# A change to a kernel

A Trainium2 kernel in raw Bass. Each change is traced through the code before it is run; then its result is given, and at the end why.

## The inputs

From the reference program:

~~~python
kernel_name = 'mk_hybrid_d1_jaxref_r8_677da6'
~~~

The reference program's inputs, by name, type and shape:

~~~text
L0_attn_a_x: float32 [4, 512, 256]
L0_attn_a_wq: float32 [256, 256]
L0_attn_a_wk: float32 [256, 256]
L0_attn_a_wv: float32 [256, 256]
L0_attn_a_wo: float32 [256, 256]
L0_attn_a_fq1_w: float32 [16, 16]
L0_attn_a_fq1_b: float32 [16]
L0_attn_a_fq2_w: float32 [16, 16]
L0_attn_a_fq2_b: float32 [16]
L0_attn_a_fk1_w: float32 [16, 16]
L0_attn_a_fk1_b: float32 [16]
L0_attn_a_fk2_w: float32 [16, 16]
L0_attn_a_fk2_b: float32 [16]
L0_attn_a_norm_w: float32 [16]
L0_attn_b_qkv_w: float32 [768, 256]
L0_attn_b_qkv_b: float32 [768]
L0_attn_b_out_w: float32 [256, 256]
L0_attn_b_out_b: float32 [256]
L0_ffn_gate_w: float32 [8, 256]
L0_ffn_expert_gate: float32 [8, 176, 256]
L0_ffn_expert_up: float32 [8, 176, 256]
L0_ffn_expert_down: float32 [8, 256, 176]
L0_ffn_shared_gate: float32 [352, 256]
L0_ffn_shared_up: float32 [352, 256]
L0_ffn_shared_down: float32 [256, 352]
~~~

## The kernel

This version passes the check below. Parts that the changes do not touch are left out, as marked.

~~~python
from contextlib import ExitStack
import numpy as np
import concourse.bass as bass
from concourse import mybir
ALU = mybir.AluOpType
ACT = mybir.ActivationFunctionType
AX_X = mybir.AxisListType.X
F32 = mybir.dt.float32
F32R = mybir.dt.float32r
BF16 = mybir.dt.bfloat16
U32 = mybir.dt.uint32
P = 128
B, L, D = 4, 512, 256
T = L // P
KD = D // P
H = 16
DK = D // H
EPS = 1e-5
E, I, ISH = 8, 176, 352
LEAD = 32
FP = LEAD + ISH + E * I
FT = FP // P
SHARED = LEAD + ISH
SHARED_TILES = SHARED // P
CH = FP // 2
TS = 5
NEG = -1e30
C_ID, C_TRI, C_BD, C_EVEN, C_ODD, C_IOTA, C_HALF, C_ONE, C_DIAG, C_EMB, C_END = 0, 128, 256, 384, 385, 386, 394, 410, 411, 443, 955
V_Q1, V_Q2, V_K1, V_K2, V_NW, V_BQ, V_BK, V_END = 0, 1, 2, 3, 4, 5, 7, 9
SHIFT = 3 * DK
NT = H // 2
NJ = 6
QUERY_JOBS = (((0, 3, 0),), ((1, 3, 0),), ((0, 2, 0), (0, 0, 384)), ((1, 2, 0), (1, 0, 384)), ((0, 1, 0),), ((1, 1, 0),))
KEY_JOBS = (((0, 0, 0),), ((1, 0, 0),), ((0, 3, 0), (0, 1, 128)), ((1, 3, 0), (1, 1, 128)), ((0, 2, 0),), ((1, 2, 0),))
def slot(y):
    return min(y, 4), (y == 5) * 2 * P, 4 * P if y < 4 else 2 * P
def diagonals(jobs, by_key):
    return [c if by_key else c + t * P for _, t, c in jobs]
def ring_jobs():
    phases = {}
    for tau in range(-3, NT + 1):
# ... lines 42 to 46 left out
        if tau + 3 < NT:
            jobs += [("stack", tau + 3, op) for op in range(2)]
        if tau >= 2 and tau % 2 == 0:
            jobs.append(("outputs", tau // 2 - 1))
        phases[tau] = jobs
    return phases
RING = ring_jobs()
RING_AT = {job: i for i, job in enumerate(j for tau in sorted(RING) for j in RING[tau])}
NR = len(RING_AT)
def build(nc, x_in, wqk, wv_t, wo_t, fmap, vecs, qkv_t, out_t, rows_b, gu_t, down_t, consts, sel_in, out):
    ctx = ExitStack()
    with ctx:
        def sb(name, shape, dt=F32):
            return ctx.enter_context(nc.sbuf_tensor(name, shape, dt))
        def sem(name):
            return ctx.enter_context(nc.semaphore(name))
        w_feat = sb("w_feat", [P, 2, 4, KD, D], F32R)
        w_v = sb("w_v", [P, 2, KD, D], F32R)
        w_o = sb("w_o", [P, 2, KD, D], F32R)
        w_qkv = sb("w_qkv", [P, 2, KD, 3 * D], F32R)
        w_out = sb("w_out", [P, 2, KD, D], F32R)
# ... lines 68 to 75 left out
        ident16 = sb("ident16", [P, P], BF16)
        neg16 = sb("neg16", [P, P], BF16)
        sel16 = sb("sel16", [32, FP - SHARED], BF16)
        vec = sb("vec", [P, V_END])
        rowb = sb("rowb", [P, 2, D])
        xin = sb("xin", [P, T, D])
        x = sb("x", [P, T, D])
        xn = sb("xn", [P, T, D])
        xt = sb("xt", [P, 2, KD, L], F32R)
        qk = sb("qk", [P, 4, L])
        ks = sb("ks", [P, 2, KD, L], F32R)
        qs = sb("qs", [P, 2, KD, 2, L], F32R)
        hs = qs[:, :, :, :, :].rearrange("p a b c l -> p (a b c) l")
        vp = sb("vp", [P, T, H // 2, 4, DK])
        work = sb("work", [P, 5, L])
        kvm = sb("kvm", [P, 3, D])
        ktok = xn
        sq = work[:, 4, 0:D]
        scale = work[:, 4, D:2 * D]
        on = xn[:, :, :].rearrange("p a l -> p (a l)").rearrange("p (k l) -> p k l", k=KD)
        wqk_raw = x[:, :, :].rearrange("p (w h) i -> p w h i", w=2)
        bd = work[:, 4, :].rearrange("p (w n) -> p w n", w=4)
        sel_a, sel_n = 1024, FP - SHARED
        sel_raw = (xin[0:32, :, :].rearrange("p a l -> p (a l)"), kvm[0:32, :, :].rearrange("p a l -> p (a l)")[:, 0:sel_n - sel_a])
        st6 = sb("st6", [P, T, 6])
        mv = sb("mv", [P, T, 2])
        ve = sb("ve", [P, H])
        rstd = sb("rstd", [P, T])
        sc16 = sb("sc16", [P, 2, H])
        mx = sb("mx", [P, 2, T])
        stack = qs[:, :, :, :, :].rearrange("p a b c l -> p (a b) c l")[:, 0:3]
        spread = qs[:, 1, 1, 1, 0:19 * DK]
        probs = work
        raw = xin[:, :, :].rearrange("p (a t) l -> p a (t l)", a=2)
        shifts = kvm[:, :, :].rearrange("p a l -> p (a l)")[:, 0:L].rearrange("p (t n) -> p t n", t=T)
        kflat = kvm[:, :, :].rearrange("p a n -> p (a n)")
        def small(slot, n, dt=F32):
            a = kflat[:, slot * T * E:(slot + n) * T * E].bitcast(dt)
            return a.rearrange("p (t e) -> p t e", t=T) if n == 1 else a.rearrange("p (n t e) -> p n t e", n=n, t=T)
# ... lines 115 to 122 left out
        fm = vp[:, 0, 0, :, :]
        wflat = work[:, :, :].rearrange("p a l -> p (a l)")
        qflat = qk[:, :, :].rearrange("p a l -> p (a l)")
        xflat = xn[:, :, :].rearrange("p a l -> p (a l)")
        bank = ctx.enter_context(nc.psum_tensor("bank", [P, 8, 512], F32))
        places = [wflat[:, 0:CH], wflat[:, CH:2 * CH], qflat[:, 0:CH], qflat[:, CH:2 * CH], xflat[:, 0:CH]]
        l_cst = sem("l_cst"); l_wa = sem("l_wa"); l_x = sem("l_x")
        pieces = [(wv_t, w_v, None), (wo_t, w_o, V_NW), (out_t, w_out, None)]
        pieces = [(s.rearrange("(k p) n -> p k n", p=P), w[:, 0], w[:, 1], (KD, s.shape[1]), f) for s, w, f in pieces]
        for k in range(KD):
# ... lines 133 to 142 left out
        NPC, NPL = len(pieces), len(places)
        def wide_at(c):
            return x[:, c % 2, :]
        def v_at(t, h0, h1):
            return vp[:, t, h0 // 2:h1 // 2, 0:4:3, :]
        def staged(i):
            shape = pieces[i][3]
            n = int(np.prod(shape))
            a = places[i % NPL][:, 0:n]
            return a if len(shape) == 1 else a.rearrange("p (a n) -> p a n", a=shape[0])
        l_pc = [sem(f"l_pc{i}") for i in range(NPL)]
        w_hi = sem("w_hi")
        w_lo = sem("w_lo")
        p_bd = sem("p_bd"); p_fold = sem("p_fold"); p_fhi = sem("p_fhi"); p_flo = sem("p_flo"); p_c16 = sem("p_c16")
        s_bn = sem("s_bn"); s_ag = sem("s_ag"); s_ve = sem("s_ve"); s_rs = sem("s_rs")
        s_tok = sem("s_tok")
        s_tr = sem("s_tr")
        s_hi = sem("s_hi")
        s_lo = sem("s_lo")
        s_sc16 = sem("s_sc16")
        s_wd = sem("s_wd")
        s_bc = sem("s_bc")
        s_bcs = sem("s_bcs")
        s_on = sem("s_on")
        s_onh = sem("s_onh")
        s_onl = sem("s_onl")
        s_qm = sem("s_qm")
        s_pj = sem("s_pj")
        s_tmp = sem("s_tmp")
        s_qk = sem("s_qk")
        s_sph = sem("s_sph")
        s_spl = sem("s_spl")
        s_vp = sem("s_vp")
        s_vs = sem("s_vs")
        s_kt = sem("s_kt")
        s_ktok = sem("s_ktok")
        s_kv = sem("s_kv")
        s_kvm = sem("s_kvm")
        s_sc = sem("s_sc")
        s_st = sem("s_st")
        s_pv = sem("s_pv")
        s_sq = sem("s_sq")
        s_me = sem("s_me")
        s_op = sem("s_op")
        s_res = sem("s_res")
        s_lc = sem("s_lc")
# ... lines 189 to 217 left out
        GV = 16
# ... lines 219 to 245 left out
        def piece_in(eng, i):
            eng.wait_ge(l_pc[i % NPL], 16 * (i // NPL + 1))
        @block.gpsimd
        def _(pool):
            def fill(dst, value):
                src = iota8[:, value:value + 1].broadcast_to(dst.shape)
                return nc.gpsimd.tensor_tensor(dst, src, src, ALU.mult)
            def beside_v(value):
                to = vp[:, :, :, 1:3, :].rearrange("p t n g e -> p (t n) (g e)")
                src = iota8[:, None, value:value + 1].broadcast_to([P, T * H // 2, 2 * DK])
                nc.gpsimd.tensor_tensor(to, src, src, ALU.mult).then_inc(s_one, 1)
            with pool.Fori(0, B) as b:
                def rsqrt_ln(s):
                    pool.wait_ge(s_ve, b * 4 + (s + 1))
                    nc.gpsimd.tensor_tensor(rstd[:, 0:T], ve[:, 0:T], cst[:, C_HALF:C_HALF + T], ALU.pow).then_inc(s_rs, 1)
                rsqrt_ln(0)
                for c in range(T):
                    if c >= 2:
                        pool.wait_ge(s_wd, b * 4 + (c - 1))
                    pool.wait_ge(s_me, b * T + (c + 1))
                    nc.gpsimd.tensor_tensor(sc16[:, c % 2, :], ve[:, :], cst[:, C_HALF:C_HALF + H], ALU.pow).then_inc(s_sc16, 1)
                rsqrt_ln(1)
                pool.wait_ge(s_pv, b * 8 + 8)
                beside_v(1)
                pool.wait_ge(s_op, b * 4 + 1)
                fill(spread, 0).then_inc(s_pool, 1)
                pool.wait_ge(s_dn, b * (2 * FT) + FT)
                fill(kflat[:, 0:L], 0).then_inc(s_pool, 1)
                pool.wait_ge(s_pool, b * 6 + 2)
                for even_odd in range(2):
# ... lines 276 to 278 left out
                    nc.gpsimd.tensor_tensor(spread[:, c:c + 2 * DK].rearrange("p (g d) -> p g d", g=2), diag2, diag2,
                                            ALU.mult).then_inc(s_pool, 1)
                    c = (9 + 2 + 4 * even_odd) * DK
                    nc.gpsimd.tensor_tensor(spread[:, c:c + DK], diag, diag, ALU.mult).then_inc(s_pool, 1)
                rsqrt_ln(2)
                pool.wait_ge(s_tok, b * (4 * TS) + 12)
# ... lines 285 to 291 left out
        def _(act):
            act.wait_ge(l_wa, 48)
            for w in range(4):
                act.wait_ge(p_fold, w + 1)
                nc.scalar.copy(w_feat[:, 0, w, :, :], bank[:, w, :].rearrange("p (k n) -> p k n", k=KD)).then_inc(p_fhi, 1)
            for i, (_, hi, _, _, factor) in enumerate(pieces):
                piece_in(act, i)
                if factor is None:
                    nc.scalar.copy(hi, staged(i)).then_inc(w_hi, 1)
                else:
                    nc.scalar.activation(hi, staged(i), ACT.Copy, scale=vec[:, factor:factor + 1]).then_inc(w_hi, 1)
            with act.Fori(0, B) as b:
                def split_hi(i):
                    for k in range(KD):
                        act.wait_ge(s_tr, b * (2 * TS) + (2 * i + k + 1))
                        nc.scalar.copy(xt[:, 0, k, :], bank[:, k, :]).then_inc(s_hi, 1)
                def split_qk_hi(n, half, is_q):
                    act.wait_ge(s_qk, b * 8 + n)
                    if not is_q:
                        nc.scalar.copy(ks[:, 0, half, :], qk[:, half, :]).then_inc(s_sph, 1)
                    else:
                        for odd in range(2):
                            nc.scalar.activation(qs[:, 0, half, odd, :], qk[:, 2 + half, :], ACT.Copy,
                                                 scale=cst[:, C_EVEN + odd:C_EVEN + odd + 1]).then_inc(s_sph, 1)
                def widen(c):
                    act.wait_ge(s_sc16, b * 4 + (c + 1))
                    if c == 0:
                        act.wait_ge(s_out, b * 16 + 16)
                    if c >= 2:
                        act.wait_ge(s_bc, b * 4 + (c - 1))
                    nc.scalar.copy(wide_at(c).rearrange("p (h d) -> p h d", d=DK),
                                   sc16[:, c % 2, :, None].broadcast_to([P, H, DK])).then_inc(s_wd, 1)
                def scale_out(c):
                    act.wait_ge(s_bc, b * 4 + (c + 1))
                    if c:
                        act.wait_ge(s_on, b * 4 + c)
                    nc.scalar.copy(scale, bank[:, 4 + c % 2, D:2 * D]).then_inc(s_bcs, 1)
                def high_out(c):
                    act.wait_ge(s_on, b * 4 + (c + 1))
                    cols = slice(c * P, (c + 1) * P)
                    nc.scalar.copy(xt[:, 0, :, cols], on[:, :, cols]).then_inc(s_onh, 1)
                split_hi(0)
                for j in range(4):
                    act.wait_ge(s_pj, b * 4 + (j + 1))
                    if j >= 2:
                        act.wait_ge(s_qk, b * 8 + (j - 1))
                    nc.scalar.activation(work[:, j % 2, :], bank[:, (2 * j + 2) % 8, :], ACT.Identity,
                                         bias=vec[:, (V_K1, V_K1, V_Q1, V_Q1)[j]:(V_K1, V_K1, V_Q1, V_Q1)[j] + 1]
                                         ).then_inc(s_tmp, 1)
                    if j >= 1:
                        split_qk_hi(j, (j - 1) % 2, j - 1 >= 2)
                split_qk_hi(4, 1, True)
                for t in range(T):
                    act.wait_ge(s_vp, b * 4 + (t // 2 + 1))
                    nc.scalar.copy(v_at(t, 0, H), bank[:, 2 + t // 2, (t % 2) * D:(t % 2 + 1) * D].rearrange(
                        "p (n a e) -> p n a e", a=2, e=DK)).then_inc(s_vs, 1)
                for i in range(2):
                    act.wait_ge(s_kt, b * 2 + (i + 1))
                    nc.scalar.copy(ktok[:, :, i * P:(i + 1) * P], bank[:, 4 + i, :].rearrange("p (t n) -> p t n", t=T)
                                   ).then_inc(s_ktok, 1)
                for c in range(T):
                    act.wait_ge(s_pv, b * 8 + 2 * (c + 1))
                    if c:
                        act.wait_ge(s_qm, b * T + c)
                    nc.scalar.activation(sq, bank[:, 4 + c % 2, 0:D], ACT.Square).then_inc(s_sq, 1)
                    if c:
                        widen(c - 1)
                        scale_out(c - 1)
                        high_out(c - 1)
                widen(T - 1)
                scale_out(T - 1)
                high_out(T - 1)
                def ffn(f):
                    split_hi(1 if f == 0 else 4)
                    def high(i):
                        act.wait_ge(s_h, b * (2 * FT) + (f * FT + i + 1))
                        if i >= 3:
                            act.wait_ge(s_dn, b * (2 * FT) + (f * FT + i - 2))
                        nc.scalar.copy(hs[:, 2 * (i % 3), :], work[:, 3 + i % 2, :]).then_inc(s_hh, 1)
                    for i in range(FT):
                        act.wait_ge(s_up, b * (2 * FT) + (f * FT + i + 1))
                        if i == 0:
                            nc.scalar.copy(logits, bank[:, 4, :]).then_inc(s_lc, 1)
                        nc.scalar.activation(work[:, i % 2, :], bank[:, 4 + i % 2, :], ACT.Silu).then_inc(s_sg, 1)
                        if i >= 1:
                            high(i - 1)
                        if i == 1:
                            act.wait_ge(s_gv, b * (2 * GV) + (f * GV + 2))
                            nc.scalar.activation(gb[:, :, :], ga[:, :, :], ACT.Exp).then_inc(s_ge, 1)
                    high(FT - 1)
                ffn(0)
                split_hi(2)
                def half_high(half):
                    for op in range(2):
                        act.wait_ge(s_qk, b * 8 + (4 + 2 * half + op + 1))
                        nc.scalar.copy(ks[:, 0, op, :], qk[:, 2 * op + half, :]).then_inc(s_bh, 1)
                def raw_out(r):
                    act.wait_ge(s_pvb, b * (NT * NJ) + (2 * r + 2) * NJ)
                    if r >= 2:
                        act.wait_ge(s_tok, b * (4 * TS) + (12 + r - 1))
                    nc.scalar.copy(raw[:, r % 2, :], bank[:, 6 + r % 2, :]).then_inc(s_u, 1)
                half_high(0)
                for tau in range(NT):
                    for y in range(NJ):
                        act.wait_ge(s_k, b * (NT * NJ) + (tau * NJ + y + 1))
                        if tau:
                            act.wait_ge(s_pvb, b * (NT * NJ) + ((tau - 1) * NJ + y + 1))
                        at, c, n = slot(y)
                        nc.scalar.activation(probs[:, at, c:c + n], bank[:, 3 + y % 3, 0:n], ACT.Exp,
                                             scale=DK ** -0.5).then_inc(s_e, 1)
                        if y == 2 and tau % 2 == 0 and tau:
                            raw_out(tau // 2 - 1)
                    if tau == 0:
                        act.wait_ge(s_x, b * NR + HALF1)
                        half_high(1)
                raw_out(NT // 2 - 1)
# ... lines 408 to 410 left out
        def _(dve):
            dve.wait_ge(l_cst, 48)
            nc.vector.tensor_copy(ident16[:, :], ident).then_inc(p_c16, 1)
            nc.vector.tensor_scalar(neg16[:, :], tri, 1.0, -NEG, ALU.subtract, ALU.mult).then_inc(p_c16, 1)
            nc.vector.tensor_copy(sel16[:, 0:sel_a], sel_raw[0]).then_inc(p_c16, 1)
            nc.vector.tensor_copy(sel16[:, sel_a:sel_n], sel_raw[1]).then_inc(p_c16, 1)
            nc.vector.memset(c16[:, :, 3 * E:32], 0.0).then_inc(p_c16, 1)
            dve.wait_ge(l_wa, 48)
            for w in range(4):
                src = fm[:, w, None, :].broadcast_to([P, P // DK, DK])
                nc.vector.scalar_tensor_tensor(bd[:, w, :].rearrange("p (h d) -> p h d", d=DK), src, DK ** -0.5 if w == 0 else 1.0,
                                               bdmask.rearrange("p (h d) -> p h d", d=DK), ALU.mult, ALU.mult
                                               ).then_inc(p_bd, 1)
            nc.vector.tensor_scalar(vec[:, V_Q1:V_Q1 + 1], vec[:, V_Q1:V_Q1 + 1], DK ** -0.5, None, ALU.mult).then_inc(p_bd, 1)
            dve.wait_ge(p_bd, 4)
            nc.vector.memset(vp[:, :, :, :, :], 0.0).then_inc(s_one, 1)
# ... lines 427 to 430 left out
            for i, (_, hi, lo, _, factor) in enumerate(pieces):
# ... lines 432 to 434 left out
                else:
                    nc.vector.scalar_tensor_tensor(lo, staged(i), vec[:, factor:factor + 1], hi.bitcast(F32),
                                                   ALU.mult, ALU.subtract).then_inc(w_lo, 1)
            dve.wait_ge(w_lo, NPC)
            dve.wait_ge(p_c16, 5)
            dve.wait_ge(s_one, 1)
            with dve.Fori(0, B) as b:
                def carry(semaphore, value):
                    dve.wait_ge(semaphore, value)
                    carried[0] += 1
                    nc.vector.tensor_copy(spare[:, carried[0]:carried[0] + 1], cst[:, C_ODD:C_ODD + 1])
                carried = [-1]
                def layernorm(s, src):
                    for t in range(T):
                        nc.vector.bn_stats(st6[:, t, :], src[:, t, :]).then_inc(s_bn, 1)
                    carry(s_bn, b * 16 + (4 * s + 4))
                    for t in range(T):
                        nc.vector.bn_aggr(mv[:, t, :], st6[:, t, :]).then_inc(s_ag, 1)
                    dve.wait_ge(s_ag, b * 16 + (4 * s + 4))
                    nc.vector.tensor_scalar(ve[:, 0:T], mv[:, :, 1], EPS, None, ALU.add).then_inc(s_ve, 1)
                    dve.wait_ge(s_rs, b * 4 + (s + 1))
                    for t in range(T):
                        nc.vector.tensor_scalar(xn[:, t, :], src[:, t, :], mv[:, t, 0:1], rstd[:, t:t + 1],
                                                ALU.subtract, ALU.mult).then_inc(s_tok, 1)
                def split_lo(i):
                    for k in range(KD):
                        dve.wait_ge(s_hi, b * (2 * TS) + (2 * i + k + 1))
                        nc.vector.tensor_tensor(xt[:, 1, k, :], bank[:, k, :], xt[:, 0, k, :].bitcast(F32),
                                                ALU.subtract).then_inc(s_lo, 1)
                def split_qk_lo(n, half, is_q):
                    dve.wait_ge(s_sph, b * 6 + n)
                    if not is_q:
                        nc.vector.tensor_tensor(ks[:, 1, half, :], qk[:, half, :], ks[:, 0, half, :].bitcast(F32),
                                                ALU.subtract).then_inc(s_spl, 1)
                    else:
                        for odd in range(2):
                            nc.vector.scalar_tensor_tensor(qs[:, 1, half, odd, :], qk[:, 2 + half, :],
                                                           cst[:, C_EVEN + odd:C_EVEN + odd + 1],
                                                           qs[:, 0, half, odd, :].bitcast(F32),
                                                           ALU.mult, ALU.subtract).then_inc(s_spl, 1)
                def scaled(c):
                    dve.wait_ge(s_bcs, b * 4 + (c + 1))
                    nc.vector.tensor_tensor(on[:, :, c * P:(c + 1) * P],
                                            bank[:, 4 + c % 2, 0:D].rearrange("p (k l) -> p k l", k=KD),
                                            scale.rearrange("p (k l) -> p k l", k=KD), ALU.mult).then_inc(s_on, 1)
                def low_out(c):
                    dve.wait_ge(s_onh, b * 4 + (c + 1))
                    cols = slice(c * P, (c + 1) * P)
                    nc.vector.tensor_tensor(xt[:, 1, :, cols], on[:, :, cols], xt[:, 0, :, cols].bitcast(F32),
                                            ALU.subtract).then_inc(s_onl, 1)
                def residual(n, first, base):
                    for i in range(2):
                        nc.vector.tensor_tensor(x[:, 2 * i:2 * i + 2, :], base[:, 2 * i:2 * i + 2, :],
                                                bank[:, first + i, :].rearrange("p (t n) -> p t n", t=2),
                                                ALU.add).then_inc(s_res, 1)
                    dve.wait_ge(s_res, b * 8 + (2 * n + 2))
                dve.wait_ge(l_x, b * 16 + 16)
                layernorm(0, xin)
                split_lo(0)
                for j in range(4):
                    dve.wait_ge(s_tmp, b * 4 + (j + 1))
                    v2 = (V_K2, V_K2, V_Q2, V_Q2)[j]
                    nc.vector.scalar_tensor_tensor(qk[:, j, :], bank[:, (2 * j + 3) % 8, :], vec[:, v2:v2 + 1],
                                                   work[:, j % 2, :], ALU.add, ALU.mult).then_inc(s_qk, 1)
                for n, half, is_q in ((1, 0, False), (2, 1, False), (4, 0, True), (6, 1, True)):
                    split_qk_lo(n, half, is_q)
                def scores_out(m):
                    dve.wait_ge(s_sc, b * 8 + (m + 1))
                    if m >= 2:
                        dve.wait_ge(s_pv, b * 8 + (m - 1))
                    for i in range(2):
                        nc.vector.tensor_tensor(work[:, 2 * (m % 2) + i, :].rearrange("p (h c) -> p h c", h=4),
                                                bank[:, 2 * (m % 2) + i, :].rearrange("p (h c) -> p h c", h=4),
                                                tri[:, None, :].broadcast_to([P, 4, P]), ALU.mult).then_inc(s_st, 1)
                def states_out():
                    for i, (lo, hi) in enumerate(((0, 2), (2, 3))):
                        dve.wait_ge(s_kv, b * 2 + (i + 1))
                        n = 2 * (hi - lo)
                        nc.vector.tensor_tensor(kvm[:, lo:hi, :].rearrange("p a (h n) -> p (a h) n", n=P),
                                                bank[:, 6 + i, 0:n * P].rearrange("p (a n) -> p a n", n=P),
                                                bdmask[:, None, :].broadcast_to([P, n, P]), ALU.mult).then_inc(s_kvm, 1)
                def mean_squares(c):
                    dve.wait_ge(s_qm, b * T + (c + 1))
                    if c:
                        dve.wait_ge(s_sc16, b * 4 + c)
                    nc.vector.tensor_scalar(ve[:, :], bank[:, 6 + c % 2, 0:H], 1.0 / DK, EPS, ALU.mult, ALU.add
                                            ).then_inc(s_me, 1)
                scores_out(0)
                states_out()
                for m in range(1, 8):
                    scores_out(m)
                    if m >= 4 and m % 2 == 0:
                        mean_squares(m // 2 - 2)
                    if m >= 5 and m % 2 == 1:
                        scaled((m - 5) // 2)
                        low_out((m - 5) // 2)
                mean_squares(2)
                scaled(2)
                low_out(2)
                mean_squares(3)
                scaled(3)
                low_out(3)
                dve.wait_ge(s_op, b * 4 + 2)
                dve.wait_ge(s_out, b * 16 + 16)
                residual(0, 2, xin)
                def ffn(f):
                    i0 = 1 if f == 0 else 4
                    layernorm(1 if f == 0 else 3, x)
                    split_lo(i0)
                    g = [f * GV]
                    def step(ins, wait=True):
                        g[0] += 1
                        ins.then_inc(s_gv, 1)
                        if wait:
                            dve.wait_ge(s_gv, b * (2 * GV) + g[0])
                    def wide(a):
                        return a.broadcast_to([P, T, E])
                    def routing():
# ... lines 553 to 558 left out
                        step(nc.vector.reciprocal(gs[:, 2, :], gs[:, 1, :]))
                        step(nc.vector.tensor_tensor(ga[:, :, :], gb[:, :, :], wide(gs[:, 2, :, None]), ALU.mult), False)
                        carry(s_gv, b * (2 * GV) + g[0])
                        for t in range(T):
# ... lines 563 to 571 left out
                        for j in range(2):
                            nc.vector.tensor_tensor(gw[:, j, :], gtop[:, :, j], gs[:, 1, :], ALU.mult)
                            ins = nc.vector.tensor_tensor(geq[:, j, :, :], iota8[:, None, :].broadcast_to([P, T, E]),
                                                          wide(gidf[:, :, j:j + 1]), ALU.is_equal)
                        step(ins)
                        for j in range(2):
                            ins = nc.vector.tensor_tensor(cmb[:, j, :, :], geq[:, j, :, :], wide(gw[:, j, :, None]), ALU.mult)
                        step(ins)
                        step(nc.vector.tensor_tensor(ga[:, :, :], cmb[:, 0, :, :], cmb[:, 1, :, :], ALU.add))
# ... lines 581 to 586 left out
                    def n(i):
                        return b * (2 * FT) + (f * FT + i + 1)
                    def low(i):
                        dve.wait_ge(s_hh, n(i))
                        nc.vector.tensor_tensor(hs[:, 2 * (i % 3) + 1, :], work[:, 3 + i % 2, :],
                                                hs[:, 2 * (i % 3), :].bitcast(F32), ALU.subtract).then_inc(s_hl, 1)
                    for i in range(FT):
# ... lines 594 to 597 left out
                        if i < SHARED_TILES:
                            nc.vector.tensor_tensor(work[:, 3 + i % 2, :], bank[:, 6 + i % 2, :], work[:, i % 2, :],
                                                    ALU.mult).then_inc(s_h, 1)
                        else:
                            if i > SHARED_TILES:
                                dve.wait_ge(s_h, n(i - 1))
                            nc.vector.tensor_tensor(work[:, 2, :], bank[:, 6 + i % 2, :], work[:, i % 2, :],
                                                    ALU.mult).then_inc(s_t1, 1)
                            dve.wait_ge(s_t1, b * (2 * (FT - SHARED_TILES)) + (f * (FT - SHARED_TILES) + i - SHARED_TILES + 1))
                            nc.vector.tensor_tensor(work[:, 3 + i % 2, :], bank[:, 2 + i % 2, :], work[:, 2, :],
                                                    ALU.mult).then_inc(s_h, 1)
                        if i >= 1:
                            low(i - 1)
# ... lines 611 to 618 left out
                def half_low(half):
                    for op in range(2):
                        dve.wait_ge(s_bh, b * 4 + (2 * half + op + 1))
                        nc.vector.tensor_tensor(ks[:, 1, op, :], qk[:, 2 * op + half, :],
                                                ks[:, 0, op, :].bitcast(F32), ALU.subtract).then_inc(s_bl, 1)
                for n in range(4):
# ... lines 625 to 627 left out
                    nc.vector.scalar_tensor_tensor(qk[:, 2 * op + half, :], bank[:, 2 + n, :], vec[:, c:c + 1], emb,
                                                   ALU.add, ALU.mult).then_inc(s_qk, 1)
                    if n == 2:
                        half_low(0)
                def v_out(i):
                    dve.wait_ge(s_vp, b * 4 + (2 + i + 1))
                    for t in (2 * i, 2 * i + 1):
                        nc.vector.tensor_tensor(v_at(t, 0, H), bank[:, 6 + i, (t % 2) * D:(t % 2 + 1) * D].rearrange(
                            "p (n a e) -> p n a e", a=2, e=DK), rowb[:, 0, :].rearrange("p (n a e) -> p n a e", a=2, e=DK),
                                                ALU.add).then_inc(s_vs, 1)
                def shift_out(tau, src):
                    nc.vector.tensor_tensor(stack[:, tau % 3, 1, :], stack[:, tau % 3, 1, :].bitcast(F32), src,
                                            ALU.add).then_inc(s_xf, 1)
                def maxima(tau, n, src):
# ... lines 642 to 650 left out
                    if n == NJ - 1:
# ... lines 652 to 657 left out
                        nc.vector.scalar_tensor_tensor(at[:, :, :, SHIFT + 1].bitcast(F32R), mx[:, :, :], -1.0,
                                                       at[:, :, :, SHIFT], ALU.mult, ALU.subtract).then_inc(s_sh, 1)
                def stack_out(tau, op, src):
                    if op == 0:
                        nc.vector.tensor_scalar(stack[:, tau % 3, 0, :], src, cst[:, C_ONE:C_ONE + 1], None, ALU.add
                                                ).then_inc(s_xf, 1)
                    else:
                        nc.vector.tensor_copy(stack[:, tau % 3, 1, :], src).then_inc(s_xf, 1)
# ... lines 666 to 697 left out
                split_lo(3)
                dve.wait_ge(s_op, b * 4 + 4)
                dve.wait_ge(s_xb, b + 1)
                residual(2, 2, x)
# ... lines 702 to 704 left out
        def _(pe):
# ... lines 706 to 717 left out
            with pe.Fori(0, B) as b:
                PASSES = ((0, 0), (1, 0), (0, 1))
                def transposed(i):
                    for t in range(T):
                        pe.wait_ge(s_tok, b * (4 * TS) + (4 * i + t + 1))
                        for k in range(KD):
                            ins = nc.tensor.matmul(bank[:, k, t * P:(t + 1) * P], xn[:, t, k * P:(k + 1) * P], ident,
                                                   start=True, stop=True, is_transpose=True)
                            if t == T - 1:
                                ins.then_inc(s_tr, 1)
                def ready(i):
                    pe.wait_ge(s_lo, b * (2 * TS) + (2 * i + 2))
                def by_feature(dst, weight):
                    for n, (k, (a, c)) in enumerate((k, ac) for k in range(KD) for ac in PASSES):
                        ins = nc.tensor.matmul(dst, weight(a, k), xt[:, c, k, :], start=(n == 0), stop=(n == 3 * KD - 1))
                    return ins
                def by_token(dst, t, weight, first):
                    for n, (k, (a, c)) in enumerate((k, ac) for k in range(KD) for ac in PASSES):
                        ins = nc.tensor.matmul(dst, xt[:, a, k, t * P:(t + 1) * P], weight(c, k),
                                               start=(first and n == 0), stop=(n == 3 * KD - 1), skip_group_check=True)
                    return ins
                def two_banks(first, weight, done, before=lambda t: None):
                    for t in range(T):
                        before(t)
                        ins = by_token(bank[:, first + t // 2, (t % 2) * D:(t % 2 + 1) * D], t, weight, t % 2 == 0)
                        if t % 2:
                            ins.then_inc(done, 1)
                transposed(0)
                ready(0)
                for j in range(4):
                    half, pair = j % 2, (2, 2, 0, 0)[j]
                    for i in range(2):
                        ins = by_feature(bank[:, (2 * j + 2 + i) % 8, :],
                                         lambda a, k: w_feat[:, a, pair + i, k, half * P:(half + 1) * P])
                    ins.then_inc(s_pj, 1)
                pe.wait_ge(s_qk, b * 8 + 1)
                two_banks(2, lambda c, k: w_v[:, c, k, :], s_vp)
                for half in range(KD):
                    pe.wait_ge(s_qk, b * 8 + 2)
                    for t in range(T):
                        ins = nc.tensor.matmul(bank[:, 4 + half, t * P:(t + 1) * P], qk[:, half, t * P:(t + 1) * P],
                                               ident, start=True, stop=True, is_transpose=True)
                    ins.then_inc(s_kt, 1)
                def scores(m):
                    c = m // 2
                    if m >= 2:
                        pe.wait_ge(s_st, b * 16 + 2 * (m - 1))
                    cols = slice(c * P, (c + 1) * P)
                    for half in range(KD):
                        for n, (a, q) in enumerate(PASSES):
                            for i in range(2):
                                rows = slice(32 * (2 * (m % 2) + i), 32 * (2 * (m % 2) + i) + 32)
                                ins = nc.tensor.matmul(bank[:, 2 * (m % 2) + i, half * 2 * P:(half + 1) * 2 * P],
                                                       ks[rows, a, half, cols], qs[rows, q, half, :, cols],
                                                       start=(n == 0), stop=(n == 2))
                    ins.then_inc(s_sc, 1)
                def states():
                    pe.wait_ge(s_ktok, b * 2 + 2)
                    pe.wait_ge(s_vs, b * (2 * T) + T)
                    for n in range(1, T):
                        for half in range(KD):
                            cols = slice(half * P, (half + 1) * P)
                            at = ((n - 1) % 2) * D + half * P
                            for c in range(n):
                                ins = nc.tensor.matmul(bank[:, 6 + (n - 1) // 2, at:at + P], ktok[:, c, cols],
                                                       v_at(c, 8 * half, 8 * half + 8), start=(c == 0), stop=(c == n - 1))
                        if n >= 2:
                            ins.then_inc(s_kv, 1)
                def products(m):
                    c, o = m // 2, 4 + m // 2 % 2
                    if m % 2 == 0:
                        if c == 1:
                            pe.wait_ge(s_kvm, b * 2 + 2)
                        if c >= 2:
                            pe.wait_ge(s_on, b * 4 + (c - 1))
                        if c:
                            for half in range(KD):
                                cols = slice(half * P, (half + 1) * P)
                                nc.tensor.matmul(bank[:, o, cols], kvm[:, c - 1, cols], qk[:, 2 + half, c * P:(c + 1) * P],
                                                 start=(half == 0), stop=False, skip_group_check=True)
                    pe.wait_ge(s_st, b * 16 + 2 * (m + 1))
                    for hp in range(4):
                        half, odd = hp // 2, hp % 2
                        for i in range(2):
                            r = 2 * (m % 2) + i
                            ins = nc.tensor.matmul(bank[32 * r:32 * r + 32, o, half * P:(half + 1) * P],
                                                   vp[:, c, half * 4 + r, 2 * odd:2 * odd + 2, :],
                                                   work[:, r, hp * P:(hp + 1) * P],
                                                   start=(c == 0 and odd == 0), stop=(odd == 1), skip_group_check=True,
                                                   tile_position=(0, 32 * r))
                    ins.then_inc(s_pv, 1)
                def squares_summed(c):
                    pe.wait_ge(s_sq, b * T + (c + 1))
                    if c >= 2:
                        pe.wait_ge(s_me, b * T + (c - 1))
                    for half in range(KD):
                        ins = nc.tensor.matmul(bank[:, 6 + c % 2, half * 8:half * 8 + 8], sq[:, half * P:(half + 1) * P],
                                               bdmask[:, 0:P:DK], start=(half == 0), stop=True, skip_group_check=True)
                    ins.then_inc(s_qm, 1)
                def scales_turned(c):
                    pe.wait_ge(s_wd, b * 4 + (c + 1))
                    for half in range(KD):
                        ins = nc.tensor.matmul(bank[:, 4 + c % 2, D + half * P:D + (half + 1) * P],
                                               wide_at(c)[:, half * P:(half + 1) * P], ident,
                                               start=True, stop=True, is_transpose=True)
                    ins.then_inc(s_bc, 1)
                pe.wait_ge(s_qk, b * 8 + 4)
                pe.wait_ge(s_spl, b * 6 + 6)
                pe.wait_ge(s_one, b * 2 + 1)
                scores(0)
                states()
                scores(1)
                for m in range(8):
                    products(m)
                    if m + 2 < 8:
                        scores(m + 2)
                    if m >= 2 and m % 2 == 0:
                        squares_summed(m // 2 - 1)
                    if m >= 3 and m % 2 == 1:
                        scales_turned(m // 2 - 1)
                squares_summed(3)
                scales_turned(3)
                two_banks(2, lambda c, k: w_o[:, c, k, :], s_op, lambda t: pe.wait_ge(s_onl, b * 4 + (t + 1)))
                def ffn(f):
                    i0 = 1 if f == 0 else 4
                    transposed(i0)
                    ready(i0)
                    def n(i):
                        return b * (2 * FT) + (f * FT + i + 1)
                    def up(i):
                        cols = slice(i * P, (i + 1) * P)
                        if i >= 2:
                            pe.wait_ge(s_h, n(i - 2))
                        for g in range(2):
                            ins = by_feature(bank[:, 4 + 2 * g + i % 2, :], lambda a, k: w_gu[:, a, g, k, cols])
                        if i == SHARED_TILES:
                            pe.wait_ge(s_c16, b * 2 + (f + 1))
                            for t in range(T):
                                ins = nc.tensor.matmul(bank[0:32, 2, t * 64:(t + 1) * 64].bitcast(BF16), c16[:, t, :],
                                                       ident16[:, :], start=True, stop=True, is_transpose=True)
                            ins.then_inc(s_ctp, 1)
                            pe.wait_ge(s_ct, b * 2 + (f + 1))
                        if i >= SHARED_TILES:
                            ins = nc.tensor.matmul(bank[:, 2 + i % 2, :], sel16[:, i * P - SHARED:(i + 1) * P - SHARED], ct16, start=True, stop=True)
                        ins.then_inc(s_up, 1)
                    def down(i):
                        pe.wait_ge(s_hl, n(i))
                        s = 2 * (i % 3)
                        for t in range(T):
                            for a, c in PASSES:
                                ins = nc.tensor.matmul(bank[:, t // 2, (t % 2) * D:(t % 2 + 1) * D],
                                                       hs[:, s + a, t * P:(t + 1) * P], w_dn[:, c, i, :],
                                                       start=(i == 0 and t % 2 == 0 and a == 0 and c == 0),
                                                       stop=(i == FT - 1), skip_group_check=True)
                        ins.then_inc(s_dn, 1)
                    for i in range(FT + 2):
                        if i < FT:
                            up(i)
                        if i == 1:
                            pe.wait_ge(s_lc, b * 2 + (f + 1))
                            for t in range(T):
                                ins = nc.tensor.matmul(bank[:, 2, t * P:(t + 1) * P], logits[:, t * P:(t + 1) * P],
                                                       ident, start=True, stop=True, is_transpose=True)
                            ins.then_inc(s_lg, 1)
                        if i >= 2:
                            down(i - 2)
# ... lines 884 to 886 left out
                for n in range(4):
                    cols = slice(((2, 0)[n % 2] + n // 2) * P, ((2, 0)[n % 2] + n // 2 + 1) * P)
                    ins = by_feature(bank[:, 2 + n, :], lambda a, k: w_qkv[:, a, k, cols])
                    ins.then_inc(s_bp, 1)
                def v_projected(i):
                    for t in (2 * i, 2 * i + 1):
                        ins = by_token(bank[:, 6 + i, (t % 2) * D:(t % 2 + 1) * D], t,
                                       lambda c, k: w_qkv[:, c, k, 2 * D:3 * D], t % 2 == 0)
                    ins.then_inc(s_vp, 1)
                def masks(o, starts, by_key):
                    for i, c in enumerate(starts):
                        nc.tensor.matmul(bank[:, o, c:c + P], (ident16 if by_key else neg16)[:, :],
                                         (neg16 if by_key else ident16)[:, :], start=(i == 0), stop=False,
                                         skip_group_check=True)
                def ring(job):
                    k = RING_AT[job]
                    if k >= 3:
                        pe.wait_ge(s_xf, b * NR + (k - 2))
                    return k % 3
                def turned_shifts(tau):
                    o = ring(("shift", tau))
                    pe.wait_ge(s_sh, b * (2 * NT) + 2 * (tau + 1))
                    for t in range(T):
                        ins = nc.tensor.matmul(bank[:, o, t * P:(t + 1) * P], shifts[:, t, :], ident,
                                               start=True, stop=True, is_transpose=True)
                    ins.then_inc(s_x, 1)
                def scores_by_query(tau, n):
                    o = ring(("scores", tau, n))
                    if n == 0:
                        pe.wait_ge(s_xf, b * NR + (RING_AT["stack", tau, 1] + 1))
                    masks(o, diagonals(QUERY_JOBS[n], False), False)
                    for a, qt, c in QUERY_JOBS[n]:
                        rows = slice(64 * a, 64 * a + 64)
                        ins = nc.tensor.matmul(bank[:, o, c:c + (qt + 1) * P], stack[rows, tau % 3, 1, qt * P:(qt + 1) * P],
                                               stack[rows, tau % 3, 0, 0:(qt + 1) * P], start=False, stop=True,
                                               skip_group_check=True)
                    ins.then_inc(s_x, 1)
                def stacked(tau, op):
                    o = ring(("stack", tau, op))
                    pe.wait_ge(s_bl, b * 4 + (2 * (tau // 4) + op + 1))
                    if tau == 0 and op == 0:
                        pe.wait_ge(s_pool, b * 6 + 6)
                    rows = slice(32 * (tau % 4), 32 * (tau % 4) + 32)
                    high, low = ((1, 9), (0, 11))[op]
                    nc.tensor.matmul(bank[:, o, :], spread[rows, high * DK:high * DK + P], ks[rows, 0, op, :],
                                     start=True, stop=False)
                    nc.tensor.matmul(bank[:, o, :], spread[rows, low * DK:low * DK + P], ks[rows, 1, op, :],
                                     start=False, stop=True).then_inc(s_x, 1)
                def turned_outputs(r):
                    o = ring(("outputs", r))
                    pe.wait_ge(s_u, b * 4 + (r + 1))
                    for t in range(T):
                        ins = nc.tensor.matmul(bank[:, o, t * P:(t + 1) * P], raw[:, r % 2, t * P:(t + 1) * P], ident,
                                               start=True, stop=True, is_transpose=True)
                    ins.then_inc(s_x, 1)
# ... lines 942 to 1004 left out
def _layout(n):
    def tiled(a):
        return np.tile(a, P // DK)
# ... lines 1008 to 1019 left out
    return {
# ... lines 1021 to 1024 left out
        "fmap": np.stack([np.tile(m.T, (P // DK, 1)) for m in maps], axis=1),
# ... lines 1026 to 1034 left out
def _constants():
# ... lines 1036 to 1051 left out
    c[:, C_EMB:C_EMB + L] = np.tile(emb.T, (P // DK, 1))
    return c
def _selector():
    s = np.zeros((32, FP - SHARED), np.float32)
    for j in range(E * I):
        s[j // I:3 * E:E, j] = 1.0
    return s
def kernel(**inputs):
# ... lines 1060 to 1063 left out
    for name, a in _layout(inputs).items():
        a = np.ascontiguousarray(a)
        arrays[f"in_{name}"] = a
        args.append(nc.dram_tensor(f"in_{name}", a.shape, mybir.dt.from_np(a.dtype), kind="ExternalInput").ap())
    args.append(nc.dram_tensor("out_0", (B, L, D), F32, kind="ExternalOutput").ap())
# ... lines 1069 to 1072 left out
~~~

## The check

Each version is built for the chip and then run in the instruction-level simulator with its race detector on. The run must end, and the outputs must be finite and agree with the reference within bounds. A version can fail by a data race, a semaphore race, a deadlock, NaN or inf, wrong values, a read of memory that it has not written, or a refusal by the build. The simulator fills memory that was never written with NaN and refuses most reads of bytes that still belong to an earlier tile.

## Change 1, to the kernel above

~~~diff
--- before.py
+++ after.py
@@ -91,7 +91,6 @@
         kvm = sb("kvm", [P, 3, D])
         ktok = xn
         sq = work[:, 4, 0:D]
-        scale = work[:, 4, D:2 * D]
         on = xn[:, :, :].rearrange("p a l -> p (a l)").rearrange("p (k l) -> p k l", k=KD)
         wqk_raw = x[:, :, :].rearrange("p (w h) i -> p w h i", w=2)
         bd = work[:, 4, :].rearrange("p (w n) -> p w n", w=4)
@@ -162,7 +161,7 @@
         s_sc16 = sem("s_sc16")
         s_wd = sem("s_wd")
         s_bc = sem("s_bc")
-        s_bcs = sem("s_bcs")
+        s_oc = sem("s_oc")
         s_on = sem("s_on")
         s_onh = sem("s_onh")
         s_onl = sem("s_onl")
@@ -321,11 +320,6 @@
                         act.wait_ge(s_bc, b * 4 + (c - 1))
                     nc.scalar.copy(wide_at(c).rearrange("p (h d) -> p h d", d=DK),
                                    sc16[:, c % 2, :, None].broadcast_to([P, H, DK])).then_inc(s_wd, 1)
-                def scale_out(c):
-                    act.wait_ge(s_bc, b * 4 + (c + 1))
-                    if c:
-                        act.wait_ge(s_on, b * 4 + c)
-                    nc.scalar.copy(scale, bank[:, 4 + c % 2, D:2 * D]).then_inc(s_bcs, 1)
                 def high_out(c):
                     act.wait_ge(s_on, b * 4 + (c + 1))
                     cols = slice(c * P, (c + 1) * P)
@@ -350,16 +344,16 @@
                     nc.scalar.copy(ktok[:, :, i * P:(i + 1) * P], bank[:, 4 + i, :].rearrange("p (t n) -> p t n", t=T)
                                    ).then_inc(s_ktok, 1)
                 for c in range(T):
-                    act.wait_ge(s_pv, b * 8 + 2 * (c + 1))
+                    act.wait_ge(s_oc, b * 4 + (c + 1))
                     if c:
                         act.wait_ge(s_qm, b * T + c)
-                    nc.scalar.activation(sq, bank[:, 4 + c % 2, 0:D], ACT.Square).then_inc(s_sq, 1)
-                    if c:
+                    nc.scalar.activation(sq.rearrange("p (k l) -> p k l", k=KD), on[:, :, c * P:(c + 1) * P], ACT.Square).then_inc(s_sq, 1)
+                    if c >= 1:
                         widen(c - 1)
-                        scale_out(c - 1)
-                        high_out(c - 1)
+                    if c >= 2:
+                        high_out(c - 2)
                 widen(T - 1)
-                scale_out(T - 1)
+                high_out(T - 2)
                 high_out(T - 1)
                 def ffn(f):
                     split_hi(1 if f == 0 else 4)
@@ -472,11 +466,16 @@
                                                            cst[:, C_EVEN + odd:C_EVEN + odd + 1],
                                                            qs[:, 0, half, odd, :].bitcast(F32),
                                                            ALU.mult, ALU.subtract).then_inc(s_spl, 1)
+                def outputs_raw(c):
+                    dve.wait_ge(s_pv, b * 8 + 2 * (c + 1))
+                    nc.vector.tensor_copy(on[:, :, c * P:(c + 1) * P],
+                                          bank[:, 4 + c % 2, 0:D].rearrange("p (k l) -> p k l", k=KD)).then_inc(s_oc, 1)
                 def scaled(c):
-                    dve.wait_ge(s_bcs, b * 4 + (c + 1))
-                    nc.vector.tensor_tensor(on[:, :, c * P:(c + 1) * P],
-                                            bank[:, 4 + c % 2, 0:D].rearrange("p (k l) -> p k l", k=KD),
-                                            scale.rearrange("p (k l) -> p k l", k=KD), ALU.mult).then_inc(s_on, 1)
+                    dve.wait_ge(s_bc, b * 4 + (c + 1))
+                    dve.wait_ge(s_oc, b * 4 + (c + 1))
+                    nc.vector.tensor_tensor(on[:, :, c * P:(c + 1) * P], on[:, :, c * P:(c + 1) * P],
+                                            bank[:, 6 + c % 2, D:2 * D].rearrange("p (k l) -> p k l", k=KD), ALU.mult
+                                            ).then_inc(s_on, 1)
                 def low_out(c):
                     dve.wait_ge(s_onh, b * 4 + (c + 1))
                     cols = slice(c * P, (c + 1) * P)
@@ -523,15 +522,19 @@
                 states_out()
                 for m in range(1, 8):
                     scores_out(m)
+                    if m >= 3 and m % 2 == 1:
+                        outputs_raw((m - 3) // 2)
                     if m >= 4 and m % 2 == 0:
                         mean_squares(m // 2 - 2)
-                    if m >= 5 and m % 2 == 1:
-                        scaled((m - 5) // 2)
-                        low_out((m - 5) // 2)
+                scaled(0)
+                low_out(0)
                 mean_squares(2)
+                scaled(1)
+                outputs_raw(3)
+                mean_squares(3)
+                low_out(1)
                 scaled(2)
                 low_out(2)
-                mean_squares(3)
                 scaled(3)
                 low_out(3)
                 dve.wait_ge(s_op, b * 4 + 2)
@@ -789,7 +792,7 @@
                         if c == 1:
                             pe.wait_ge(s_kvm, b * 2 + 2)
                         if c >= 2:
-                            pe.wait_ge(s_on, b * 4 + (c - 1))
+                            pe.wait_ge(s_oc, b * 4 + (c - 1))
                         if c:
                             for half in range(KD):
                                 cols = slice(half * P, (half + 1) * P)
@@ -809,15 +812,17 @@
                 def squares_summed(c):
                     pe.wait_ge(s_sq, b * T + (c + 1))
                     if c >= 2:
-                        pe.wait_ge(s_me, b * T + (c - 1))
+                        pe.wait_ge(s_on, b * 4 + (c - 1))
                     for half in range(KD):
                         ins = nc.tensor.matmul(bank[:, 6 + c % 2, half * 8:half * 8 + 8], sq[:, half * P:(half + 1) * P],
                                                bdmask[:, 0:P:DK], start=(half == 0), stop=True, skip_group_check=True)
                     ins.then_inc(s_qm, 1)
                 def scales_turned(c):
                     pe.wait_ge(s_wd, b * 4 + (c + 1))
+                    if c >= 2:
+                        pe.wait_ge(s_on, b * 4 + (c - 1))
                     for half in range(KD):
-                        ins = nc.tensor.matmul(bank[:, 4 + c % 2, D + half * P:D + (half + 1) * P],
+                        ins = nc.tensor.matmul(bank[:, 6 + c % 2, D + half * P:D + (half + 1) * P],
                                                wide_at(c)[:, half * P:(half + 1) * P], ident,
                                                start=True, stop=True, is_transpose=True)
                     ins.then_inc(s_bc, 1)
@@ -833,11 +838,15 @@
                         scores(m + 2)
                     if m >= 2 and m % 2 == 0:
                         squares_summed(m // 2 - 1)
-                    if m >= 3 and m % 2 == 1:
-                        scales_turned(m // 2 - 1)
+                    if m >= 4 and m % 2 == 0:
+                        scales_turned(m // 2 - 2)
                 squares_summed(3)
-                scales_turned(3)
-                two_banks(2, lambda c, k: w_o[:, c, k, :], s_op, lambda t: pe.wait_ge(s_onl, b * 4 + (t + 1)))
+                scales_turned(2)
+                def before_output(t):
+                    if t == 3:
+                        scales_turned(3)
+                    pe.wait_ge(s_onl, b * 4 + (t + 1))
+                two_banks(2, lambda c, k: w_o[:, c, k, :], s_op, before_output)
                 def ffn(f):
                     i0 = 1 if f == 0 else 4
                     transposed(i0)
~~~

### Trace

1. Hunks in order.
- The name `scale` (`work[:, 4, D:2D]`) goes. Semaphore `s_bcs` becomes `s_oc`.
- ACT: `scale_out` goes. Square now waits on `s_oc` and reads `on` instead of bank 4+c%2. `high_out` moves one trip later.
- DVE: the new `outputs_raw(c)` copies bank 4+c%2 to `on` and increments `s_oc`. `scaled(c)` multiplies `on` in place by bank 6+c%2, columns D:2D. The call order changes.
- PE: `products` waits `s_oc` instead of `s_on`. `squares_summed` waits `s_on` instead of `s_me`. `scales_turned` moves to bank 6+c%2 with an `s_on` wait and later calls. `scales_turned(3)` is issued inside `two_banks` before t=3.

2. Names and operands. `scale_out` and `scaled` were the printed users of `scale` and `s_bcs`, and both are changed. The left-out lines cannot be checked for these names. `outputs_raw` is a VectorE read of PSUM with fp32 SBUF output. `scaled` has one SBUF and one PSUM input, within the one-PSUM-tensor limit that the Trainium skill's PSUM page gives. `sq` and `on[:, :, cols]` are both [P, 2, 128]. `sq` column half*P+l still means feature half, token l, so the matmul's operand keeps its meaning.

3. `on` lies over `ktok` (both are `xn`). Can `outputs_raw(0)` overwrite keys that `states()` still reads? It waits `s_pv >= b*8+2`, which `products(1)` increments. PE issues `states()` before that, and matmuls complete in program order. ACT's `ktok` copies precede through `s_ktok`. Later products read `kvm`, `qk`, `vp` and `work`, not `ktok`. Safe.

4. Banks 4 and 5. `products(4)` (c=2, bank 4) waits `s_oc` 1, so `outputs_raw(0)` has read it. `products(6)` (c=3, bank 5) waits `s_oc` 2, after `outputs_raw(1)`. Square no longer reads PSUM, so DVE is the only reader and the weaker wait covers it. For c=0 and c=1 the former contents are the key transposes, read before `s_ktok` 2, which `states` awaits. Scales no longer share these banks.

5. Bank 6, in order.
- `squares_summed(0)` at m=2 follows `products(2)`, which waits `s_kvm` 2, so `states_out` has left banks 6 and 7.
- `mean_squares(0)` waits `s_qm` 1.
- `scales_turned(0)` at m=4 waits `s_wd` 1, which follows `s_sc16` 1, which follows `s_me` 1: the read is over.
- `scaled(0)` waits `s_bc` 1.
- `squares_summed(2)` waits `s_on` 1, its completion.
- `mean_squares(2)` waits `s_qm` 3, and `scales_turned(2)` waits `s_wd` 3, behind `s_me` 3.
- `scaled(2)` waits `s_bc` 3.
Every PE write and DVE read of the bank is ordered.

6. Bank 7 likewise: `squares_summed(1)`, `mean_squares(1)` at `s_qm` 2, `scales_turned(1)` at `s_wd` 2 (behind `s_me` 2), `scaled(1)` at `s_bc` 2, `squares_summed(3)` at `s_on` 2, `mean_squares(3)` at `s_qm` 4, `scales_turned(3)` at `s_wd` 4, `scaled(3)` at `s_bc` 4. The start flags clear the whole bank's bits but not data. The two half matmuls of `squares_summed` are consecutive, so the second one finds clear bits and overwrites. The transposes accumulate nothing.

7. Does the in-place `scaled(c)` destroy `on` before Square has read it? It waits `s_bc` c+1. Backwards: `s_wd` c+1, `s_sc16` c+1, `s_me` c+1, `s_qm` c+1, `s_sq` c+1. Square(c) has finished. The same-engine read after write is covered by the wait on `s_oc`, and `low_out` by `s_onh`, which needs `s_on`. Square(2) may run beside `scaled(0)`, but on columns 256:384 against 0:128 of each half: different bytes.

8. Deadlock, first part. `products(1)` gives `s_pv` 2 and `scores(3)` gives `s_sc` 4; DVE m=3 then runs `outputs_raw(0)` for `s_oc` 1. ACT gives `s_sq` 1; PE m=2 gives `s_qm` 1. PE m=3 gives `s_pv` 4. DVE m=4 gives `s_me` 1, m=5 gives `s_oc` 2. ACT c=1 gives `s_sq` 2, and `widen(0)` gives `s_wd` 1. PE m=4 passes `squares_summed(1)` and `scales_turned(0)`; m=5 gives `s_pv` 6 and `s_sc` 8.

9. Deadlock, second part. DVE m=6 gives `s_me` 2, m=7 gives `s_oc` 3; `scaled(0)` gives `s_on` 1. ACT c=2 gives `s_sq` 3, `s_wd` 2, `s_onh` 1, which releases `low_out(0)`. PE m=6 gives `s_qm` 3 and `s_bc` 2; m=7 gives `s_pv` 8. `squares_summed(3)` needs `s_sq` 4 and `s_on` 2. DVE: `mean_squares(2)`, `scaled(1)` gives `s_on` 2, `outputs_raw(3)` gives `s_oc` 4. ACT c=3 gives `s_sq` 4, `s_wd` 3, `s_onh` 2. PE then gives `s_qm` 4 and `s_bc` 3; DVE `mean_squares(3)` gives `s_me` 4, then `low_out(1)` and `scaled(2)` for `s_on` 3.

10. Tail. Pool c=3 needs `s_wd` 2 and `s_me` 4; `widen(3)` gives `s_wd` 4; `high_out(2)` gives `s_onh` 3; `low_out(2)` gives `s_onl` 3. PE passes t=0, 1, 2, then `scales_turned(3)` needs `s_wd` 4 and `s_on` 2 and gives `s_bc` 4. `scaled(3)`, `high_out(3)`, `low_out(3)` release t=3. No cycle. The inserted transpose writes bank 7, so the open accumulation bits of bank 3 (t=2 before t=3, separate columns) stay intact.

11. Reused buffers. `sq` is rewritten after `s_qm` c. `x[:, 0]` is rewritten by `widen(2)` after `s_bc` 1, and `x[:, 1]` by `widen(3)` after `s_bc` 2. `wide_at(3)` is read before t=3 increments `s_op` 2, which `residual(0)` awaits. `ve` is rewritten after `s_sc16` c, and `sc16` is guarded by `s_wd`. `high_out(2)` writes `xt` columns 256:384 while PE may read t=0 columns: disjoint.

12. Semaphore counts: `s_oc` gets four increments per batch from DVE alone, matching `b * 4`. `s_on`, `s_bc`, `s_sq`, `s_me` and `s_onh` keep four, each from one engine. Nothing drifts over four batches.

13. Weighing. No fault was found. The riskiest new access is the in-place multiply in `scaled` against ACT's Square of the same columns; `dve.wait_ge(s_bc, b * 4 + (c + 1))` closes it through the `s_sq` chain. Next is bank 6+c%2 shared by squares and scales, closed by `pe.wait_ge(s_on, b * 4 + (c - 1))` and `s_wd`. The forecast is a pass, with small doubt left for the unprinted lines.

Verdict before the run: it passes the check (chance of passing: 93 in 100).

### Result

The version passed the check.

## Why change 1 passed

A near version failed with a data race:

~~~text
PsumBankConflict: PSUM bank conflict (core 0): DVE READ(bank) and the earlier Activation READ(bank) both use PSUM bank 4, partitions 0-31, and nothing orders them: the earlier instruction is Activation instruction #41 and engine DVE is only synchronized with Activation instructions through #40.
Prior Instruction I-303 : ACT Activation wait:S[s_pv]>=R[Activation_tmp_265] out=[dt.float32@work_set+2048:[[2560, 128], [1, 256]]] in=[dt.float32@bank_set+2048:[[4096, 128], [1, 256]], 0, 1, 0] func=ActivationFunctionType.Square  update:S[s_sq]++1
[cut]
~~~

From that version to this one:

~~~diff
--- before.py
+++ after.py
@@ -345,8 +345,8 @@
                                    ).then_inc(s_ktok, 1)
                 for c in range(T):
-                    act.wait_ge(s_pv, b * 8 + 2 * (c + 1))
+                    act.wait_ge(s_oc, b * 4 + (c + 1))
                     if c:
                         act.wait_ge(s_qm, b * T + c)
-                    nc.scalar.activation(sq, bank[:, 4 + c % 2, 0:D], ACT.Square).then_inc(s_sq, 1)
+                    nc.scalar.activation(sq.rearrange("p (k l) -> p k l", k=KD), on[:, :, c * P:(c + 1) * P], ACT.Square).then_inc(s_sq, 1)
                     if c >= 1:
                         widen(c - 1)
@@ -527,12 +527,11 @@
                     if m >= 4 and m % 2 == 0:
                         mean_squares(m // 2 - 2)
-                    if m == 6:
-                        scaled(0)
-                        low_out(0)
+                scaled(0)
+                low_out(0)
                 mean_squares(2)
                 scaled(1)
-                low_out(1)
                 outputs_raw(3)
                 mean_squares(3)
+                low_out(1)
                 scaled(2)
                 low_out(2)
@@ -795,5 +794,4 @@
                         if c >= 2:
                             pe.wait_ge(s_oc, b * 4 + (c - 1))
-                            pe.wait_ge(s_sq, b * T + (c - 1))
                         if c:
                             for half in range(KD):
@@ -815,5 +813,5 @@
                     pe.wait_ge(s_sq, b * T + (c + 1))
                     if c >= 2:
-                        pe.wait_ge(s_me, b * T + (c - 1))
+                        pe.wait_ge(s_on, b * 4 + (c - 1))
                     for half in range(KD):
                         ins = nc.tensor.matmul(bank[:, 6 + c % 2, half * 8:half * 8 + 8], sq[:, half * P:(half + 1) * P],
~~~

The easiest place to break was the first read of bank `4 + c % 2` after `s_pv`. In the near version two engines read it. ACT's Square took `bank[:, 4 + c % 2, 0:D]` after `s_pv`, and DVE's `outputs_raw` waits for that same `s_pv` count. The message prints I-303 with func Square, input offset 2048 = 4 x 512, which is bank 4, and says nothing orders DVE's read after it. The DVE instruction is cut off; it is likely `outputs_raw(0)`.

The rule comes from the message and from the Trainium skill's PSUM page: two engines on one bank and quadrant collide, even read against read.

Here Square reads SBUF `on` after `act.wait_ge(s_oc, b * 4 + (c + 1))`, so only DVE reads those banks at this stage. PE's next write is then covered by `pe.wait_ge(s_oc, b * 4 + (c - 1))` alone, and the near version's extra `s_sq` wait can go. In the original kernel both readers existed, but ACT's Square and `scale_out` ran before `s_bcs`, which `scaled` awaited.

The new hazard, `scaled` overwriting `on` before Square has read it, is closed by `dve.wait_ge(s_bc, b * 4 + (c + 1))`, through `s_wd`, `s_sc16`, `s_me`, `s_qm` and `s_sq`.

The trace in hindsight. The forecast was right. Step 4 decided it: "Square no longer reads PSUM, so DVE is the only reader", which is exactly what the near version lacked. Step 7 closed the in-place multiply. The semaphore walk in steps 8 to 10 recounts correctly: `s_oc` 1 to 4, `s_on` 1 before `squares_summed(2)`, `s_on` 2 before `squares_summed(3)`. Step 2 left open unprinted uses of `scale` and `s_bcs`; the pass settles that for the build. A run on a chip was not run.

To carry over. When a change adds a second engine's read of a PSUM bank, check that the two reads are ordered with each other, or that one engine now reads an SBUF copy and waits for that copy's semaphore. If the copy is later overwritten in place, trace the overwriting wait back to the other reader's completion.
